# A change to a kernel

A Trainium2 kernel in raw Bass. Each change is traced through the code before it is run; then its result is given, and at the end why.

## The inputs

From the reference program:

~~~python
kernel_name = 'mk_conv_preact_d4_conv_nhwc1024_f3d105'
~~~

The reference program's inputs, by name, type and shape:

~~~text
x: float32 [4, 16, 16, 1024]
L0_conv_Wq: float32 [1024, 1024]
L0_conv_Wk: float32 [1024, 256]
L0_conv_Wv: float32 [1024, 256]
L0_conv_q_gamma: float32 [1024]
L0_conv_q_beta: float32 [1024]
L0_conv_q_mean: float32 [1024]
L0_conv_q_var: float32 [1024]
L0_conv_v_gamma: float32 [256]
L0_conv_v_beta: float32 [256]
L0_conv_v_mean: float32 [256]
L0_conv_v_var: float32 [256]
L0_conv_rel_pos_emb: float32 [31, 31, 256, 1]
L1_conv_Wq_lb: float32 [8, 64, 1024]
L1_conv_Wk_lb: float32 [8, 64, 1024]
L1_conv_Wv_lb: float32 [8, 64, 1024]
L1_conv_Wq_la: float32 [8, 64, 1024]
L1_conv_Wk_la: float32 [8, 64, 1024]
L1_conv_Wv_la: float32 [8, 64, 1024]
L1_conv_Wo: float32 [1024, 1024]
L2_conv_qkv_w: float32 [1024, 3072]
L2_conv_qkv_b: float32 [3072]
L2_conv_proj_w: float32 [1024, 1024]
L2_conv_proj_b: float32 [1024]
L2_conv_rel_pos_h: float32 [111, 64]
L2_conv_rel_pos_w: float32 [55, 64]
L3_conv_filters: float32 [3, 3, 1, 1]
L3_conv_core0: float32 [32, 4]
L3_conv_core1: float32 [64, 64]
L3_conv_core2: float32 [64, 64]
L3_conv_core3: float32 [4, 32]
L3_conv_bias: float32 [1024]
~~~

## The kernel

This version passes the check below. Parts that the changes do not touch are left out, as marked.

~~~python
from contextlib import ExitStack
import numpy as np
import concourse.bass as bass
from concourse import mybir
F32 = mybir.dt.float32
F32R = mybir.dt.float32r
BF16 = mybir.dt.bfloat16
ALU = mybir.AluOpType
ACT = mybir.ActivationFunctionType
AX = mybir.AxisListType.X
P = 128
B = 4
SIDE = 16
N = SIDE * SIDE
T = B * N
C = 1024
CK = C // P
HALF = 512
# ... lines 19 to 21 left out
GROUP = 32
GN_EPS = 1e-5
BN_EPS = 1e-3
OUT_MODES = (4, 8, 8, 4)
RANK = 8
TT = 3 * 32
DY = 23
KROWS = 112
HB0 = 2 * 12
# ... lines 31 to 35 left out
        self.sem, self.n = sem, 0
    def up(self, ins, k=1):
        self.n += k
        ins.then_inc(self.sem, k)
        return self.n
def build(nc, A, out):
    outer = ExitStack()
    with outer:
        names = [0]
        def sem(name):
            names[0] += 1
            return outer.enter_context(nc.semaphore(f"{name}_{names[0]}"))
        def sb(ctx, name, shape, dt=F32):
            names[0] += 1
            return ctx.enter_context(nc.sbuf_tensor(f"{name}_{names[0]}", shape, dt))
# ... lines 51 to 67 stand in the diff
        r2c = sb(outer, "r2c", [TT, 4])
        weights = outer.enter_context(ExitStack())
        w_raw = sb(weights, "w_raw", [P, 2, HALF])
        w_hi = sb(weights, "w_hi", [P, 2, HALF], F32R)
        w_lo = sb(weights, "w_lo", [P, 2, HALF], F32R)
        zeros = sb(weights, "zeros", [P, HALF])
        w_landed = [sem("w_landed0"), sem("w_landed1")]
        w_hi_done = sem("w_hi_done")
        w_ready = sem("w_ready")
        w_used = sem("w_used")
        consts_in = sem("consts_in")
        x_in = [sem(f"x_in{c}") for c in range(CK)]
        def w_load(sp, n, s, waits):
            if waits:
# ... lines 82 to 94 stand in the diff
            pool.wait_ge(w_hi_done, n + 1)
            pool.tensor_tensor(w_lo[:, s, :], w_raw[:, s, :], w_hi[:, s, :].bitcast(F32),
                               ALU.subtract).then_inc(w_ready, 1)
        def w_splits(pool, n0, n1):
            with pool.Fori(n0 // 2, n1 // 2) as i:
                for s in range(2):
                    w_split(pool, i, s, True)
        def chunk_product(n, slot, cc, c, rhs_hi, rhs_lo, banks, first, last, ready=None, used=True,
                          first_bank=None):
            if cc == 0:
                nc.tensor.wait_ge(w_ready, n + 1)
# ... lines 106 to 109 left out
            for k, h in passes:
# ... lines 111 to 113 left out
                m = nc.tensor.matmul(PS[:, banks[h], :], wt[:, slot, w], x[:, c, h * HALF:h * HALF + HALF],
# ... lines 115 to 117 left out
            if cc == 3 and used:
                m.then_inc(w_used, 1)
            return m
        def block_product(n, rhs_hi, rhs_lo, banks, chunks=range(CK), used=True, first_bank=None):
            for c in chunks:
# ... lines 123 to 135 stand in the diff
            def __init__(self, batches):
                self.batches = batches
# ... lines 138 to 147 stand in the diff
                self.hi = sem("xh_ready")
                self.lo = sem("xl_ready")
                self.steps = Count(self.step)
            def chunk_stats(self, c, images=range(B)):
                for b in images:
                    src = xT[:, bass.ds(c, 1), b * N:(b + 1) * N].rearrange("p a n -> p (a n)")
                    dst = bst[:, bass.ds(c * B + b, 1), :].rearrange("p a n -> p (a n)")
                    last = nc.vector.bn_stats(dst, src)
                return last
            def aggregate(self, chunks, stats):
# ... lines 158 to 194 stand in the diff
                eng.wait_ge(self.coef, i + 1)
                if c >= 2:
                    eng.wait_ge(self.hi, c - 1)
                    eng.wait_ge(self.lo, c - 1)
# ... lines 199 to 205 stand in the diff
                        last = nc.vector.tensor_scalar(dst, src, scale, shift, ALU.mult, ALU.add)
                last.then_inc(done, 1)
            def on_vector(self, xh, xl, ytmp, after, flush=(), begin=0, wait_for_first=None):
                for c in range(begin, CK):
                    self.y(nc.vector, c, (0, 1), ytmp, self.y_dve)
                    if c == 0 and wait_for_first:
                        wait_for_first()
                    if c > begin and c - 1 not in flush:
                        self.rest(c - 1, xh, xl, ytmp)
                    if c in flush or c == CK - 1:
                        self.rest(c, xh, xl, ytmp)
                    after(c)
            def rest(self, c, xh, xl, ytmp):
                nc.vector.wait_ge(self.y_dve, c + 1)
                nc.vector.wait_ge(self.hi, c + 1)
                nc.vector.tensor_tensor(xl[:, c, :], ytmp[:, c % 2, :], xh[:, c, :].bitcast(F32),
                                        ALU.subtract).then_inc(self.lo, 1)
            def head(self, c, xh, ytmp):
                nc.scalar.wait_ge(self.y_dve, c + 1)
                nc.scalar.wait_ge(self.y_act, c + 1)
                nc.scalar.activation(xh[:, c, :], ytmp[:, c % 2, :], ACT.Copy).then_inc(self.hi, 1)
            def on_scalar(self, xh, ytmp, begin=0):
                for c0, c1 in self.batches:
                    for c in range(max(c0, begin), c1):
                        self.y(nc.scalar, c, (2, 3), ytmp, self.y_act)
                        if c > max(c0, begin, 1):
# ... lines 232 to 270 stand in the diff
        VT = sb(keep, "VT", [P, 2, T])
        ks = sb(keep, "ks", [P, B, 2, N])
        ET = sb(keep, "ET", [P, 2, 961])
        et_in = sem("et_in")
        with ExitStack() as ctx:
            xh = sb(ctx, "xh", [P, CK, T], F32R)
            xl = sb(ctx, "xl", [P, CK, T], F32R)
            ytmp = sb(ctx, "ytmp", [P, 2, T])
            qT = sb(ctx, "qT", [P, 2, T])
            KT = sb(ctx, "KT", [P, 2, T])
            bns = sb(ctx, "bns", [P, 4, 10])
            kmax = sb(ctx, "kmax", [P, B, 2])
            ksum = sb(ctx, "ksum", [P, B, 2])
# ... lines 284 to 292 stand in the diff
            q_placed = sem("q_placed")
            k_tr = sem("k_tr")
            k_max = sem("k_max")
            k_exp = sem("k_exp")
            k_rec = sem("k_rec")
            k_soft = sem("k_soft")
# ... lines 299 to 311 stand in the diff
                    nc.gpsimd.memset(neghalf[:, :], -0.5).then_inc(memset_done, 1)
                    pool.wait_ge(memset_done, 2)
# ... lines 314 to 360 stand in the diff
                                                AX, ALU.max, negate=True).then_inc(k_max, 1)
                        dve.wait_ge(k_exp, b + 1)
                        nc.vector.reciprocal(krec[:, b, :], ksum[:, b, :]).then_inc(k_rec, 1)
                        dve.wait_ge(k_rec, b + 1)
                        for jp in range(2):
                            last = nc.vector.tensor_scalar(ks[:, b, jp, :], ks[:, b, jp, :], krec[:, b, jp:jp + 1],
                                                           None, ALU.mult)
                        last.then_inc(k_soft, 1)
                    def place_q(jp):
                        for k in range(4):
                            j2, ph = k // 2, k % 2
                            dve.wait_ge(q_tr, 4 * jp + k + 1)
                            for bank in range(2):
                                for h2 in range(2):
                                    src = PS[64 * h2:64 * h2 + 64, 4 + bank, :].rearrange("p (c y x) -> p c y x", c=4, x=SIDE)
                                    dst = Qs[64 * j2:64 * j2 + 64, bass.ds(jp, 1), :]\
                                        .rearrange("p a (x y g h) -> p (a g) y x h", x=SIDE, y=SIDE, h=2)[
                                            :, 4 * bank:4 * bank + 4, 8 * ph:8 * ph + 8, :, h2]
                                    last = nc.vector.tensor_copy(dst, src)
                            last.then_inc(q_placed, 1)
                    for jp in range(2):
                        for b in (2 * jp, 2 * jp + 1):
                            soft_k(b)
# ... lines 384 to 403 stand in the diff
                                                       scale=bns[:, 2, 8 + i:9 + i])
                        else:
                            dst = dst.rearrange("p (b j t) -> p b t j", b=B, j=4)
                            src = src.rearrange("p (b t j) -> p b t j", b=B, j=4)
                            ins = nc.scalar.activation(dst, src, ACT.Copy)
                        ins.then_inc(vk_evac, 1)
                    def exp_k(b):
                        act.wait_ge(k_max, b + 1)
                        for jp in range(2):
                            last = nc.scalar.activation(ks[:, b, jp, :], PS[:, 6 + b % 2, jp * N:jp * N + N], ACT.Exp,
                                                        bias=kmax[:, b, jp:jp + 1], accum_out=ksum[:, b, jp:jp + 1])
                        last.then_inc(k_exp, 1)
                    def evac_q(jp):
                        for k in range(4):
                            n = 4 * jp + k
                            at = 2 * (k % 2)
                            act.wait_ge(w_used, 2 * n + 10)
                            nc.scalar.activation(qT[:, k % 2, :], PS[:, at:at + 2, :].rearrange("p a n -> p (a n)"),
                                                 ACT.Identity, bias=bns[:, 3, bass.ds(n, 1)],
                                                 scale=bns[:, 2, bass.ds(n, 1)]).then_inc(q_evac, 1)
                    for jp in range(2):
                        for b in (2 * jp, 2 * jp + 1):
                            exp_k(b)
# ... lines 427 to 443 stand in the diff
                                src = KT[:, mc, b * N + jp * P:b * N + jp * P + P]
                                m = nc.tensor.transpose(PS[:, 6 + b % 2, jp * N + mc * P:jp * N + mc * P + P], src, ident[:, :])
                        m.then_inc(k_tr, 1)
                    def transpose_q(n, k):
                        pe.wait_ge(q_evac, n + 1)
                        pe.wait_ge(q_placed, n + 1)
                        for tt in range(8):
# ... lines 451 to 469 stand in the diff
            G = sb(ctx, "G", [P, 2, 8, DY * SIDE])
            A2 = sb(ctx, "A2", [P, 4, 8, N])
            c0 = sb(ctx, "c0", [TT, 8, 4, 4])
            c1 = sb(ctx, "c1", [TT, 8, 2, 8])
            c2 = sb(ctx, "c2", [TT, 8, 8, 8])
            c3 = sb(ctx, "c3", [TT, 8, 4, 4])
            term = sb(ctx, "term", [TT, HALF])
            total = sb(ctx, "total", [TT, HALF])
# ... lines 478 to 516 left out
            def next_stats(eng, i):
                b, vt, nh = groups[i][1]
                evacuated(eng, i)
                chunks = (4 * nh + vt, 4 * nh + 2 + vt)
                for c in chunks:
                    norms[1].chunk_stats(c, (b,)).then_inc(norms[1].stats, 1)
# ... lines 523 to 535 stand in the diff
                    if e != name:
                        continue
                    bank = PS[:, bank_of[i], :]
                    eng.wait_ge(pe_group, i + 1)
                    if kind == "G":
# ... lines 541 to 543 left out
                        dst, src = G[:, u % 2, xi, :], bank[:, 0:DY * SIDE]
# ... lines 545 to 551 left out
                    elif kind == "A":
# ... lines 553 to 557 left out
                        ins = nc.vector.tensor_tensor(v, bank.rearrange("p (x y g) -> p x y g", x=4, y=8), v, ALU.add)
                    else:
                        b, vt, nh = d
                        v = xT[:, :, b * N:(b + 1) * N].rearrange("p (h v) n -> p v h n", v=2)[:, vt, 2 * nh:2 * nh + 2, :]
                        ins = nc.vector.tensor_tensor(v, bank.rearrange("p (h n) -> p h n", h=2), v, ALU.add)
# ... lines 563 to 572 left out
            with nc.Block() as block:
                @block.sync
                def _(sp):
                    sp.dma_start(c0[:, :, :, :].rearrange("p a b c -> p (a b c)"), A["c0"].partition_broadcast(TT)).then_inc(cores_in, 16)
                    sp.dma_start(c3[:, :, :, :].rearrange("p a b c -> p (a b c)"), A["c3"].partition_broadcast(TT)).then_inc(cores_in, 16)
# ... lines 578 to 626 left out
                def _(pe):
                    pe.wait_ge(et_in, 16)
                    for i, (kind, d, _) in enumerate(groups):
# ... lines 630 to 647 left out
                        elif kind == "A":
# ... lines 649 to 651 left out
                            for xi in range(4):
                                m = nc.tensor.transpose(bank[:, xi * P:xi * P + P], A2[:, u, 4 * xg + xi, mc * P:mc * P + P], ident[:, :])
                        else:
                            b, vt, nh = d
                            if b == vt == nh == 0:
                                pe.wait_ge(dve_evac, 24 + 16)
                            for mc in range(2):
                                m = nc.tensor.matmul(bank, VT[:, mc, b * N + vt * P:b * N + vt * P + P],
# ... lines 660 to 669 stand in the diff
    chunk_product, block_product, block_pair = g["chunk_product"], g["block_product"], g["block_pair"]
    norm = norms[layer]
    masked = layer == 1
    n0 = HB0 if masked else HB0 + HB1
    per_pass = 16 if masked else 8
    n1 = n0 + (HB1 if masked else HB2)
    PJ, S, PT, O = (0, 1), 2, 4, 6
# ... lines 677 to 684 left out
        at, r = 0, []
# ... lines 686 to 692 left out
    with ExitStack() as ctx:
        xh = sb(ctx, "xh", [P, CK, T], F32R)
        xl = sb(ctx, "xl", [P, CK, T], F32R)
        ytmp = sb(ctx, "ytmp", [P, 2, T])
# ... lines 697 to 720 left out
        q_evac = sem("q_evac")
# ... lines 722 to 768 left out
        with nc.Block() as block:
# ... lines 770 to 787 left out
            def _(act):
# ... lines 789 to 802 left out
                def step(j, ahead, more):
# ... lines 804 to 813 left out
                    def evac_k(half):
                        bank, part = k_banks(more)[half], slice(half * HALF, half * HALF + HALF)
                        if half:
                            act.wait_ge(w_used, n + 4)
# ... lines 818 to 849 left out
            def _(dve):
                nc.vector.memset(nmax[:, :, :], 0.0).then_inc(sum_done, 2)
                nc.vector.memset(psum_[:, :, :], 0.0).then_inc(o_ready, 1)
                def last_stats():
                    if masked:
                        for c in (5, 7):
                            norm.chunk_stats(c, (B - 1,)).then_inc(norm.stats, 1)
                    else:
                        norm.chunk_stats(7).then_inc(norm.stats, 1)
# ... lines 859 to 870 stand in the diff
                        nc.vector.memset(t[64:P, 0, :].bitcast(F32), 0.0)
                        nc.vector.memset(t[0:64, 1, :].bitcast(F32), 0.0).then_inc(zeroed, 1)
                norm.on_vector(xh, xl, ytmp, after, flush=(0,), wait_for_first=last_stats)
                if not masked:
                    dve.wait_ge(zeroed, 1)
                    nc.vector.tensor_scalar(kb[:, :], bias[:, 8:16], SCALE, None, ALU.mult).then_inc(kb_ready, 1)
                def evac_v(j, used, bank):
                    for half in range(2):
                        part = slice(half * HALF, half * HALF + HALF)
                        if bank == 0 and half == 0:
                            dve.wait_ge(v_half, j)
                        else:
                            dve.wait_ge(w_used, used)
# ... lines 884 to 889 left out
                def evac_o(j, half, grp):
# ... lines 891 to 899 left out
                    nc.vector.tensor_copy(hi, src).then_inc(o_hi, 1)
                    dve.wait_ge(o_hi, 2 * j + grp + 1)
                    nc.vector.tensor_tensor(lo, src, hi.bitcast(F32), ALU.subtract).then_inc(o_ready, 1)
                def take_q(j, n, ahead=None):
                    dve.wait_ge(q_evac, j + 1)
# ... lines 905 to 970 left out
                def out_pass(half):
                    base = 2 + CK * half
                    n = pass_block(half)
                    def sums(o, s):
                        x = xT[:, bass.ds(o, 1), :]
                        if masked:
                            dve.wait_ge(w_used, n + 2 * o + 2)
# ... lines 978 to 980 left out
                        else:
                            dve.wait_ge(w_used, n + o + 1)
                            x = x.rearrange("p a n -> p (a n)")
                            src = PS[:, sum_banks(half, s)[0]:sum_banks(half, s)[1] + 1, :].rearrange("p a n -> p (a n)")
                            if half:
                                ins = nc.vector.scalar_tensor_tensor(x, src, bias[:, bass.ds(o + 24, 1)], x, ALU.add, ALU.add)
                            else:
                                ins = nc.vector.tensor_tensor(x, src, x, ALU.add)
                            ins.then_inc(sum_done, 1)
                    def stats(o):
                        dve.wait_ge(sum_done, base + o + 1)
                        nxt.chunk_stats(o).then_inc(nxt.stats, 1)
                    nxt = norms[layer + 1]
# ... lines 994 to 997 left out
                    else:
                        with dve.Fori(0, CK // 2 - 1) as i:
                            for s in range(2):
# ... lines 1001 to 1024 stand in the diff
                    b, hh = u // 2, u % 2
                    for qt, (lo, hi) in enumerate(spans(ahead)):
                        at = qt * N
                        qs, ks = slice(b * N + qt * P, b * N + qt * P + P), slice(b * N + lo, b * N + hi)
                        if not masked:
                            m = nc.tensor.matmul(PS[:, S + u % 2, at + lo:at + hi], q[:, hh, qs], k[:, hh, ks],
                                                 start=True, stop=True)
                        else:
                            for i, (x, y) in enumerate(((qh, kh), (qh, kl), (ql, kh))):
# ... lines 1034 to 1140 left out
                def out_pass(half):
                    pe.wait_ge(o_ready, 8 * half + 9)
                    n = pass_block(half)
                    def out_block(o, s, begin=0):
                        pe.wait_ge(sum_done, CK * half + o + 1)
                        if half == 0 and 0 in sum_banks(half, s):
                            pe.wait_ge(q_evac, PAIRS // 2 + 1)
# ... lines 1148 to 1154 left out
                        out_block(0, 0, begin=0 if masked else 3)
                        out_block(1, 1)
                    with pe.Fori(half, CK // 2 - half) as i:
                        for s in range(2):
# ... lines 1159 to 1167 stand in the diff
def layer3(nc, A, out, outer, g):
    PS, xT, bias, ttA, ttB, r2c = (g[x] for x in ("PS", "xT", "bias", "ttA", "ttB", "r2c"))
    sem, sb, norms = (g[x] for x in ("sem", "sb", "norms"))
    norm = norms[3]
# ... lines 1172 to 1174 left out
    with ExitStack() as ctx:
        xh = sb(ctx, "xh", [P, CK, T], F32R)
        xl = sb(ctx, "xl", [P, CK, T], F32R)
        ytmp = sb(ctx, "ytmp", [P, 2, T])
# ... lines 1179 to 1205 left out
        with nc.Block() as block:
# ... lines 1207 to 1219 left out
            def _(pool):
# ... lines 1221 to 1244 left out
                for dy in range(3):
# ... lines 1246 to 1250 left out
                    if dy:
                        ins = nc.gpsimd.tensor_tensor(K[:, :, :], K[:, :, :], kt[:, :, :], ALU.add)
# ... lines 1253 to 1263 left out
            def _(act):
                def head_of_m(c):
                    for i in range(2 * c, 2 * c + 2):
                        act.wait_ge(m_done, i + 1)
                        src, hi, _ = m_views(i)
                        nc.scalar.activation(hi, src, ACT.Copy).then_inc(m_hi, 1)
# ... lines 1270 to 1296 left out
            def _(dve):
                def rest_of_m(c):
                    for i in range(2 * c, 2 * c + 2):
                        dve.wait_ge(m_hi, i + 1)
                        src, hi, lo = m_views(i)
# ... lines 1302 to 1317 stand in the diff
                def add(b):
                    for op in range(4):
                        i = 4 * b + op
                        dve.wait_ge(relu_done, i + 1)
                        x = xT[:, 2 * op:2 * op + 2, b * N:(b + 1) * N]
                        nc.vector.tensor_tensor(x, act_out[:, i % 2, :, :], x, ALU.add).then_inc(x_final, 1)
                for b in range(B):
                    for i in range(4):
                        tt, oh = i // 2, i % 2
                        dve.wait_ge(u_hi, 4 * b + i + 1)
                        nc.vector.tensor_tensor(u_view(xl, b, tt, oh), PS[:, i, :].rearrange("p (c n) -> p c n", c=4),
                                                u_view(xh, b, tt, oh).bitcast(F32), ALU.subtract).then_inc(u_lo, 1)
                    if b:
                        add(b - 1)
                add(B - 1)
# ... lines 1333 to 1342 stand in the diff
                        pe.wait_ge(m_lo, i - 3)
                    for s in range(2):
                        m = nc.tensor.matmul(PS[:, i % 4, s * 256:s * 256 + 256], BD[:, (i // 4) % 2, (2 * i + s) % QUART, :],
# ... lines 1346 to 1348 left out
                def channel_product(b):
                    if b == 0:
                        order = [(c, tt, oh) for c in range(CK) for tt in range(2) for oh in range(2)]
# ... lines 1352 to 1434 left out
    c1 = f("L3_conv_core1").reshape(8, 8, 8, 2, 4)
# ... lines 1436 to 1441 left out
    bn = [np.concatenate([cols(f(f"L0_conv_q_{x}")), cols(f(f"L0_conv_v_{x}"))], axis=1)
          for x in ("gamma", "beta", "mean", "var")]
# ... lines 1444 to 1455 left out
        "c1": np.tile(c1.transpose(1, 4, 2, 3, 0).reshape(32, P), (3, 1)),
# ... lines 1457 to 1476 left out
~~~

## The check

Each version is built for the chip and then run in the instruction-level simulator with its race detector on. The run must end, and the outputs must be finite and agree with the reference within bounds. A version can fail by a data race, a semaphore race, a deadlock, NaN or inf, wrong values, a read of memory that it has not written, or a refusal by the build. The simulator fills memory that was never written with NaN and refuses most reads of bytes that still belong to an earlier tile.

## Change 1, to the kernel above

~~~diff
--- before.py
+++ after.py
@@ -51,17 +51,17 @@
         PS = outer.enter_context(nc.psum_tensor("PS", [P, 8, HALF], F32))
         xT = sb(outer, "xT", [P, CK, T])
         ident = sb(outer, "ident", [P, P])
-        gmat = sb(outer, "gmat", [P, P])
         identb = sb(outer, "identb", [P, P], BF16)
         maskb = sb(outer, "maskb", [P, 2, P], BF16)
         bn = sb(outer, "bn", [P, 40])
         bias = sb(outer, "bias", [P, 40])
         bst = sb(outer, "bst", [P, CK * B, 6])
-        mv = sb(outer, "mv", [P, CK * B, 2])
-        sq = sb(outer, "sq", [P, CK * B])
-        gn = sb(outer, "gn", [CK * B, 4, P // GROUP])
-        gn_row = sb(outer, "gn_row", [CK * B, 2, P])
-        coef = sb(outer, "coef", [P, 2, CK * B])
+        mv = sb(outer, "mv", [P, 2, CK * B])
+        mv_t = sb(outer, "mv_t", [P, 2, CK * B])
+        gst = sb(outer, "gst", [P, 6])
+        gn = sb(outer, "gn", [P, 6])
+        gn_wide = sb(outer, "gn_wide", [P, 2, CK * B])
+        coef = sb(outer, "coef", [P, 3, 2, CK * B])
         neghalf = sb(outer, "neghalf", [P, 32])
         ttA = sb(outer, "ttA", [TT, 256], F32R)
         ttB = sb(outer, "ttB", [TT, 1024], F32R)
@@ -82,13 +82,22 @@
                 sp.wait_ge(w_ready, n - 1)
             src = A["w"][n] if isinstance(n, int) else A["w"][bass.ds(n, 1)].rearrange("a p n -> p (a n)")
             sp.dma_start(w_raw[:, s, :], src).then_inc(w_landed[s], 16)
+        def w_load_chunk(sp, c):
+            half, cols, s = c // 4, slice((c % 4) * P, (c % 4) * P + P), c % 2
+            if c >= 2:
+                sp.wait_ge(w_ready, c - 1)
+            of_v = A["w"][0:4].rearrange("(h b) p n -> h p b n", h=2)[half][:, :, cols]
+            of_k = A["w"][4:8].rearrange("(b h) p n -> h p b n", h=2)[half][:, :, cols]
+            for i, src in enumerate((of_v, of_k)):
+                dst = w_raw[:, s, 2 * P * i:2 * P * i + 2 * P].rearrange("p (b n) -> p b n", b=2)
+                sp.dma_start(dst, src).then_inc(w_landed[s], 16)
         def w_loads(sp, n0, n1):
             with sp.Fori(n0 // 2, n1 // 2) as i:
                 for s in range(2):
                     w_load(sp, 2 * i + s, s, True)
         def w_split(pool, i, s, waits):
             n = 2 * i + s
-            pool.wait_ge(w_landed[s], 16 * i + 16)
+            pool.wait_ge(w_landed[s], 32 * i + 32 if isinstance(i, int) and i < CK // 2 else 16 * i + 80)
             if waits:
                 pool.wait_ge(w_used, n - 1)
             pool.tensor_tensor(w_hi[:, s, :], w_raw[:, s, :], zeros[:, :], ALU.add).then_inc(w_hi_done, 1)
@@ -123,13 +132,11 @@
                 m = chunk_product(n + c // 4, c // 4, c % 4, c, rhs_hi, rhs_lo, banks, c == 0, c == CK - 1, used=used,
                                   first_bank=first_bank if c == CK - 1 else None)
             return m
-        def block_pair(n, rhs_hi, rhs_lo, banks_a, banks_b, ready, before, early=True):
+        def block_pair(n, rhs_hi, rhs_lo, banks_a, banks_b, ready):
             order = [(c, slot) for c in range(CK) for slot in range(2)]
-            if early:
-                for i in (5, 9):
-                    order[i], order[i + 1] = order[i + 1], order[i]
+            for i in (5, 9):
+                order[i], order[i + 1] = order[i + 1], order[i]
             for c, slot in order:
-                before(c, slot)
                 chunk_product(n + slot + 2 * (c // 4), slot, c % 4, c, rhs_hi, rhs_lo, (banks_a, banks_b)[slot],
                               c == 0, c == CK - 1, ready=None if slot else ready)
         class Norm:
@@ -138,10 +145,8 @@
                 self.stats = sem("gn_stats")
                 self.aggr = sem("gn_aggr")
                 self.step = sem("gn_step")
-                self.grouped = sem("gn_grouped")
                 self.rstd = sem("gn_rstd")
-                self.rows = sem("gn_rows")
-                self.turned = sem("gn_turned")
+                self.wide = sem("gn_wide")
                 self.coef = sem("gn_coef")
                 self.y_dve = sem("gn_y_dve")
                 self.y_act = sem("gn_y_act")
@@ -158,37 +163,32 @@
                 nc.vector.wait_ge(self.stats, stats)
                 for c in chunks:
                     for k in range(c * B, c * B + B):
-                        last = nc.vector.bn_aggr(mv[:, k, :], bst[:, k, :])
+                        last = nc.vector.bn_aggr(mv[:, :, k], bst[:, k, :])
                 last.then_inc(self.aggr, len(chunks))
-            def size(self, i):
-                c0, c1 = self.batches[i]
-                return (c1 - c0) * B, slice(c0 * B, c1 * B)
-            def squares(self, i):
-                n, ks = self.size(i)
-                nc.vector.wait_ge(self.aggr, self.batches[i][1])
-                self.steps.up(nc.vector.tensor_tensor(sq[:, ks], mv[:, ks, 0], mv[:, ks, 0], ALU.mult))
-            def variances(self, i):
+            def group_stats(self, i):
                 v, steps = nc.vector, self.steps
-                n, ks = self.size(i)
-                v.wait_ge(self.grouped, i + 1)
-                steps.up(v.tensor_copy(gn[0:n, 0, :], PS[0:n, 6, 0:4]))
+                v.wait_ge(self.aggr, self.batches[i][1])
+                steps.up(v.transpose(mv_t[:, :, :].rearrange("p a k -> p (a k)"), mv[:, :, :].rearrange("p a k -> p (a k)")))
                 v.wait_ge(self.step, steps.n)
-                steps.up(v.tensor_tensor(gn[0:n, 1, :], gn[0:n, 0, :], gn[0:n, 0, :], ALU.mult))
+                v.bn_stats(gst[:, :], mv_t[:, 0, :])
+                steps.up(v.tensor_reduce(gn[:, 2:3], mv_t[:, 1, :], AX, ALU.add))
                 v.wait_ge(self.step, steps.n)
-                steps.up(v.tensor_tensor(gn[0:n, 2, :], PS[0:n, 6, 4:8], gn[0:n, 1, :], ALU.subtract))
+                steps.up(v.bn_aggr(gn[:, 0:2], gst[:, :]))
                 v.wait_ge(self.step, steps.n)
-                steps.up(v.tensor_scalar(gn[0:n, 2, :], gn[0:n, 2, :], 0.0, GN_EPS, ALU.max, ALU.add))
-            def to_rows(self, i):
-                n, ks = self.size(i)
-                nc.vector.wait_ge(self.rstd, i + 1)
-                mean, rstd = (gn[0:n, k, :].rearrange("p (g q) -> p g q", q=1).broadcast_to([n, 4, GROUP]) for k in (0, 3))
-                nc.vector.tensor_copy(gn_row[0:n, 0, :].rearrange("p (g q) -> p g q", g=4), rstd)
-                nc.vector.scalar_tensor_tensor(gn_row[0:n, 1, :].rearrange("p (g q) -> p g q", g=4), mean, -1.0, rstd,
-                                               ALU.mult, ALU.mult).then_inc(self.rows, 1)
+                steps.up(v.tensor_scalar(gn[:, 3:4], gn[:, 2:3], 1.0 / GROUP, gn[:, 1:2], ALU.mult, ALU.add))
+                v.wait_ge(self.step, steps.n)
+                steps.up(v.tensor_scalar(gn[:, 4:5], gn[:, 3:4], 0.0, GN_EPS, ALU.max, ALU.add))
+            def power(self, i):
+                nc.gpsimd.wait_ge(self.step, 5 * i + 5)
+                nc.gpsimd.tensor_tensor(gn[:, 5:6], gn[:, 4:5], neghalf[:, 0:1], ALU.pow).then_inc(self.rstd, 1)
             def coefficients(self, i):
-                n, ks = self.size(i)
-                nc.vector.wait_ge(self.turned, i + 1)
-                nc.vector.tensor_copy(coef[:, :, ks], PS[:, 6, 8:8 + 2 * n].rearrange("p (a k) -> p a k", a=2))\
+                v = nc.vector
+                v.wait_ge(self.rstd, i + 1)
+                mean, rstd = (gn[:, k:k + 1].broadcast_to([P, CK * B]) for k in (0, 5))
+                v.tensor_copy(gn_wide[:, 0, :], rstd)
+                v.scalar_tensor_tensor(gn_wide[:, 1, :], mean, -1.0, rstd, ALU.mult, ALU.mult).then_inc(self.wide, 1)
+                v.wait_ge(self.wide, i + 1)
+                v.transpose(coef[:, i, :, :].rearrange("p a k -> p (a k)"), gn_wide[:, :, :].rearrange("p a k -> p (a k)"))\
                     .then_inc(self.coef, 1)
             def y(self, eng, c, images, ytmp, done):
                 i = next(i for i, (c0, c1) in enumerate(self.batches) if c0 <= c < c1)
@@ -199,7 +199,7 @@
                 for b in images:
                     k = c * B + b
                     dst, src = ytmp[:, c % 2, b * N:(b + 1) * N], xT[:, c, b * N:(b + 1) * N]
-                    scale, shift = coef[:, 0, k:k + 1], coef[:, 1, k:k + 1]
+                    scale, shift = coef[:, i, 0, k:k + 1], coef[:, i, 1, k:k + 1]
                     if eng is nc.scalar:
                         last = nc.scalar.activation(dst, src, ACT.Identity, bias=shift, scale=scale)
                     else:
@@ -232,39 +232,22 @@
                             self.head(c - 1, xh, ytmp)
                         if c == 0 or c == c1 - 1:
                             self.head(c, xh, ytmp)
-            def averages(self, i):
-                n, ks = self.size(i)
-                groups = gmat[:, 0:P:GROUP]
-                nc.tensor.wait_ge(self.step, 5 * i + 1)
-                nc.tensor.matmul(PS[0:n, 6, 0:4], mv[:, ks, 0], groups, start=True, stop=True)
-                nc.tensor.matmul(PS[0:n, 6, 4:8], mv[:, ks, 1], groups, start=True, stop=False)
-                nc.tensor.matmul(PS[0:n, 6, 4:8], sq[:, ks], groups, start=False, stop=True).then_inc(self.grouped, 1)
-            def turn(self, i):
-                n, ks = self.size(i)
-                nc.tensor.wait_ge(self.rows, i + 1)
-                for a in range(2):
-                    m = nc.tensor.transpose(PS[:, 6, 8 + a * n:8 + a * n + n], gn_row[0:n, a, :], ident[0:n, 0:n])
-                m.then_inc(self.turned, 1)
-            def power(self, i):
-                n, ks = self.size(i)
-                nc.gpsimd.wait_ge(self.step, 5 * i + 5)
-                nc.gpsimd.tensor_tensor(gn[0:n, 3, :], gn[0:n, 2, :], neghalf[0:n, 0:4], ALU.pow).then_inc(self.rstd, 1)
             def ready(self, c, lo):
                 if lo:
                     nc.tensor.wait_ge(self.lo, c + 1)
                 else:
                     nc.tensor.wait_ge(self.hi, c + 1)
-        norms = [Norm(((0, 4), (4, 8))), Norm(((0, 4), (4, 8))), Norm(((0, 6), (6, 8))), Norm(((0, 6), (6, 8)))]
+        norms = [Norm(((0, 1), (1, 4), (4, 8))), Norm(((0, 4), (4, 8))), Norm(((0, 6), (6, 8))), Norm(((0, 6), (6, 8)))]
         layer0(nc, A, outer, locals())
         layer12(nc, A, outer, locals(), 1)
         layer12(nc, A, outer, locals(), 2)
         weights.close()
         layer3(nc, A, out, outer, locals())
 def layer0(nc, A, outer, g):
-    PS, xT, zeros, ident, gmat, identb, maskb = (g[x] for x in ("PS", "xT", "zeros", "ident", "gmat", "identb", "maskb"))
+    PS, xT, zeros, ident, identb, maskb, mv = (g[x] for x in ("PS", "xT", "zeros", "ident", "identb", "maskb", "mv"))
     bn, bias, neghalf, ttA, ttB, r2c = (g[x] for x in ("bn", "bias", "neghalf", "ttA", "ttB", "r2c"))
     sem, sb, norms, consts_in, x_in = (g[x] for x in ("sem", "sb", "norms", "consts_in", "x_in"))
-    block_product, block_pair, w_used = g["block_product"], g["block_pair"], g["w_used"]
+    block_product, w_used, w_ready, w_hi, w_lo = (g[x] for x in ("block_product", "w_used", "w_ready", "w_hi", "w_lo"))
     norm = norms[0]
     with ExitStack() as keep:
         Qs = sb(keep, "Qs", [P, 2, B * HEADS0 * N])
@@ -284,9 +267,10 @@
             krec = sb(ctx, "krec", [P, B, 2])
             maskf = sb(ctx, "maskf", [P, 2, P])
             memset_done = sem("memset_done")
-            gn_consts = sem("gn_consts")
+            ident_in = sem("ident_in")
             bn_step = sem("bn_step")
             bn_pow = sem("bn_pow")
+            vk_done = sem("vk_done")
             vk_evac = sem("vk_evac")
             q_evac = sem("q_evac")
             q_tr = sem("q_tr")
@@ -299,13 +283,13 @@
             with nc.Block() as block:
                 @block.sync
                 def _(sp):
-                    for c in (0, 2):
-                        sp.dma_start(xT[:, c, :], A["x"][c]).then_inc(x_in[c], 16)
-                    for s in range(2):
-                        g["w_load"](sp, s, s, False)
-                    for c in (4, 6):
-                        sp.dma_start(xT[:, c, :], A["x"][c]).then_inc(x_in[c], 16)
-                    g["w_loads"](sp, 2, HB0 + 2)
+                    for c in range(CK):
+                        sp.dma_start(xT[:, c, 0:HALF], A["x"][c][:, 0:HALF]).then_inc(x_in[c], 16)
+                        if c in (0, 1):
+                            g["w_load_chunk"](sp, c)
+                    for c in range(2, CK):
+                        g["w_load_chunk"](sp, c)
+                    g["w_loads"](sp, CK, HB0 + 2)
                 @block.gpsimd
                 def _(pool):
                     nc.gpsimd.memset(zeros[:, :], 0.0).then_inc(memset_done, 1)
@@ -314,47 +298,67 @@
                     for s in range(2):
                         g["w_split"](pool, 0, s, False)
                     norm.power(0)
+                    norm.power(1)
                     pool.wait_ge(bn_step, 1)
                     nc.gpsimd.tensor_tensor(bns[:, 1, :], bns[:, 0, :], neghalf[:, 0:10], ALU.pow).then_inc(bn_pow, 1)
-                    norm.power(1)
-                    g["w_splits"](pool, 2, HB0)
+                    for c in range(2, CK):
+                        if c == 3:
+                            norm.power(2)
+                        g["w_split"](pool, c // 2, c % 2, True)
+                    g["w_splits"](pool, CK, HB0)
                 @block.vector
                 def _(dve):
                     def stats(c):
-                        dve.wait_ge(x_in[c], 16)
+                        dve.wait_ge(x_in[c], 32)
                         norm.chunk_stats(c).then_inc(norm.stats, 1)
-                    def after(c):
-                        if c == 0:
-                            dve.wait_ge(consts_in, 16 * 3)
-                            dve.wait_ge(gn_consts, 16 * 2)
-                            nc.vector.tensor_copy(identb[:, :], ident[:, :]).then_inc(q_placed, 1)
-                            nc.vector.tensor_copy(maskb[:, :, :], maskf[:, :, :])
-                            nc.vector.tensor_scalar(bns[:, 0, :], bn[:, 30:40], BN_EPS, None, ALU.add).then_inc(bn_step, 1)
-                        if c < 4:
-                            stats(c + 4)
-                        if c == 3:
-                            norm.aggregate(range(4, CK), CK)
-                            norm.squares(1)
-                            norm.variances(1)
-                            norm.to_rows(1)
-                            norm.coefficients(1)
-                        if c == 4:
-                            dve.wait_ge(bn_pow, 1)
-                            nc.vector.tensor_tensor(bns[:, 2, :], bns[:, 1, :], bn[:, 0:10], ALU.mult).then_inc(bn_step, 1)
-                        if c == 5:
-                            dve.wait_ge(bn_step, 2)
-                            nc.vector.tensor_tensor(bns[:, 3, :], bn[:, 20:30], bns[:, 2, :], ALU.mult).then_inc(bn_step, 1)
-                        if c == 6:
-                            dve.wait_ge(bn_step, 3)
-                            nc.vector.tensor_tensor(bns[:, 3, :], bn[:, 10:20], bns[:, 3, :], ALU.subtract).then_inc(bn_step, 1)
-                    for c in range(4):
-                        stats(c)
-                    norm.aggregate(range(4), 4)
-                    norm.squares(0)
-                    norm.variances(0)
-                    norm.to_rows(0)
+                    def y(c):
+                        norm.y(nc.vector, c, (0, 1), ytmp, norm.y_dve)
+                    def rest(c):
+                        norm.rest(c, xh, xl, ytmp)
+                    nc.vector.memset(mv[:, :, :], 0.0)
+                    stats(0)
+                    norm.aggregate((0,), 1)
+                    norm.group_stats(0)
+                    stats(1)
                     norm.coefficients(0)
-                    norm.on_vector(xh, xl, ytmp, after, flush=(3,))
+                    y(0)
+                    stats(2)
+                    stats(3)
+                    norm.aggregate(range(1, 4), 4)
+                    norm.group_stats(1)
+                    rest(0)
+                    norm.coefficients(1)
+                    y(1)
+                    dve.wait_ge(consts_in, 16 * 3)
+                    dve.wait_ge(ident_in, 16)
+                    nc.vector.tensor_scalar(bns[:, 0, :], bn[:, 30:40], BN_EPS, None, ALU.add).then_inc(bn_step, 1)
+                    rest(1)
+                    y(2)
+                    nc.vector.tensor_copy(identb[:, :], ident[:, :]).then_inc(q_placed, 1)
+                    nc.vector.tensor_copy(maskb[:, :, :], maskf[:, :, :])
+                    stats(4)
+                    rest(2)
+                    y(3)
+                    stats(5)
+                    rest(3)
+                    stats(6)
+                    stats(7)
+                    norm.aggregate(range(4, CK), CK)
+                    norm.group_stats(2)
+                    dve.wait_ge(bn_pow, 1)
+                    nc.vector.tensor_tensor(bns[:, 2, :], bns[:, 1, :], bn[:, 0:10], ALU.mult).then_inc(bn_step, 1)
+                    norm.coefficients(2)
+                    y(4)
+                    rest(4)
+                    dve.wait_ge(bn_step, 2)
+                    nc.vector.tensor_tensor(bns[:, 3, :], bn[:, 20:30], bns[:, 2, :], ALU.mult).then_inc(bn_step, 1)
+                    y(5)
+                    rest(5)
+                    dve.wait_ge(bn_step, 3)
+                    nc.vector.tensor_tensor(bns[:, 3, :], bn[:, 10:20], bns[:, 3, :], ALU.subtract).then_inc(bn_step, 1)
+                    for c in (6, 7):
+                        y(c)
+                        rest(c)
                     def soft_k(b):
                         dve.wait_ge(k_tr, b + 1)
                         nc.vector.tensor_reduce(kmax[:, b, :], PS[:, 6 + b % 2, :].rearrange("p (j m) -> p j m", j=2),
@@ -384,20 +388,19 @@
                         place_q(jp)
                 @block.scalar
                 def _(act):
-                    for c in (1, 3):
-                        act.dma_start(xT[:, c, :], A["x"][c]).then_inc(x_in[c], 16)
-                    act.dma_start(ident[:, :], A["ident"]).then_inc(gn_consts, 16)
-                    act.dma_start(gmat[:, :], A["gmat"]).then_inc(gn_consts, 16)
-                    for c in (5, 7):
-                        act.dma_start(xT[:, c, :], A["x"][c]).then_inc(x_in[c], 16)
+                    for c in range(CK):
+                        act.dma_start(xT[:, c, HALF:T], A["x"][c][:, HALF:T]).then_inc(x_in[c], 16)
+                    act.dma_start(ident[:, :], A["ident"]).then_inc(ident_in, 16)
                     act.dma_start(maskf[:, :, :], A["mask"].rearrange("a p n -> p a n")).then_inc(consts_in, 16)
                     act.dma_start(bn[:, :], A["bn"]).then_inc(consts_in, 16)
                     act.dma_start(bias[:, :], A["bias"]).then_inc(consts_in, 16)
                     act.dma_start(ET[:, :, :], A["emb"]).then_inc(et_in, 16)
-                    norm.on_scalar(xh, ytmp)
+                    for c in range(CK):
+                        norm.y(nc.scalar, c, (2, 3), ytmp, norm.y_act)
+                        norm.head(c, xh, ytmp)
                     act.wait_ge(bn_step, 4)
-                    for i, (dst, at) in enumerate(((VT[:, 0, :], 0), (VT[:, 1, :], 2), (KT[:, 0, :], 0), (KT[:, 1, :], 2))):
-                        act.wait_ge(w_used, (3, 4, 6, 8)[i])
+                    for i, (dst, at) in enumerate(((VT[:, 0, :], 0), (VT[:, 1, :], 2), (KT[:, 0, :], 4), (KT[:, 1, :], 6))):
+                        act.wait_ge(vk_done, i + 1)
                         src = PS[:, at:at + 2, :].rearrange("p a n -> p (a n)")
                         if i < 2:
                             ins = nc.scalar.activation(dst, src, ACT.Identity, bias=bns[:, 3, 8 + i:9 + i],
@@ -427,17 +430,24 @@
                         evac_q(jp)
                 @block.tensor
                 def _(pe):
-                    def before(c, slot):
-                        if (c, slot) == (4, 0):
-                            norm.averages(1)
-                            norm.turn(1)
-                    pe.wait_ge(gn_consts, 16 * 2)
-                    norm.averages(0)
-                    norm.turn(0)
-                    block_pair(0, xh, xl, (0, 1), (2, 3), norm.ready, before, early=False)
-                    for i in range(2, 4):
-                        pe.wait_ge(vk_evac, i - 1)
-                        block_product(2 * i, xh, xl, (2 * (i % 2), 2 * (i % 2) + 1))
+                    def vk_chunk(c):
+                        pe.wait_ge(w_ready, c + 1)
+                        tasks = [(k, blk, h) for k in range(3) for blk in range(4) for h in range(2)]
+                        if c == CK - 1:
+                            tasks.sort(key=lambda x: x[1])
+                        for k, blk, h in tasks:
+                            wt, x = ((w_hi, xh), (w_lo, xh), (w_hi, xl))[k]
+                            if blk == h == 0 and k != 1:
+                                norm.ready(c, k == 2)
+                            m = nc.tensor.matmul(PS[:, 2 * blk + h, :], wt[:, c % 2, blk * P:blk * P + P],
+                                                 x[:, c, h * HALF:h * HALF + HALF],
+                                                 start=c == 0 and k == 0, stop=c == CK - 1 and k == 2)
+                            if c == CK - 1 and (k, h) == (2, 1):
+                                m.then_inc(vk_done, 1)
+                        if c < CK - 1:
+                            m.then_inc(w_used, 1)
+                    for c in range(CK):
+                        vk_chunk(c)
                     def transpose_k(b):
                         for jp in range(2):
                             for mc in range(2):
@@ -451,19 +461,22 @@
                             m = nc.tensor.transpose(PS[:, 4 + tt // 4, (tt % 4) * P:(tt % 4) * P + P],
                                                     qT[:, k % 2, tt * P:tt * P + P], ident[:, :])
                         m.then_inc(q_tr, 1)
-                    pe.wait_ge(vk_evac, 4)
-                    for jp in range(2):
-                        if jp:
-                            pe.wait_ge(k_exp, 2)
-                        for b in (2 * jp, 2 * jp + 1):
-                            transpose_k(b)
-                        for k in range(4):
-                            n = 4 * jp + k
-                            if n >= 2:
-                                pe.wait_ge(q_evac, n - 1)
-                            block_product(8 + 2 * n, xh, xl, (2 * (k % 2), 2 * (k % 2) + 1))
-                            if n >= 1:
-                                transpose_q(n - 1, (k - 1) % 4)
+                    for n in range(8):
+                        jp, k = n // 4, n % 4
+                        if n < 2:
+                            pe.wait_ge(vk_evac, n + 1)
+                        else:
+                            pe.wait_ge(q_evac, n - 1)
+                        block_product(8 + 2 * n, xh, xl, (2 * (k % 2), 2 * (k % 2) + 1))
+                        if k == 0:
+                            if jp:
+                                pe.wait_ge(k_exp, 2)
+                            else:
+                                pe.wait_ge(vk_evac, 4)
+                            for b in (2 * jp, 2 * jp + 1):
+                                transpose_k(b)
+                        if n >= 1:
+                            transpose_q(n - 1, (k - 1) % 4)
                     transpose_q(7, 3)
         with ExitStack() as ctx:
             AT = sb(ctx, "AT", [P, 2, B * HEADS0 * N])
@@ -523,13 +536,9 @@
                 if b == B - 1:
                     norms[1].aggregate(chunks, 8 * (2 * nh + vt + 1))
                 k = i - (len(groups) - 16)
-                if k == 7:
-                    norms[1].squares(0)
-                if k == 9:
-                    norms[1].variances(0)
-                if k == 10:
-                    norms[1].to_rows(0)
-                if k == 12:
+                if k == 8:
+                    norms[1].group_stats(0)
+                if k == 11:
                     norms[1].coefficients(0)
             def read_out(eng, name):
                 for i, (kind, d, e) in enumerate(groups):
@@ -660,10 +669,6 @@
                                                      AT[:, mc, b * C + nh * HALF:b * C + nh * HALF + HALF],
                                                      start=mc == 0, stop=mc == 1)
                         m.then_inc(pe_group, 1)
-                        if kind == "Y" and i == len(groups) - 6:
-                            norms[1].averages(0)
-                        if kind == "Y" and i == len(groups) - 4:
-                            norms[1].turn(0)
 def layer12(nc, A, outer, g, layer):
     PS, xT, ident, identb, maskb, bias = (g[x] for x in ("PS", "xT", "ident", "identb", "maskb", "bias"))
     sem, sb, norms, w_used = (g[x] for x in ("sem", "sb", "norms", "w_used"))
@@ -859,12 +864,8 @@
                 def after(c):
                     if c == 0:
                         norm.aggregate(*(((5, 7), 32) if masked else ((6, 7), CK)))
-                        norm.squares(1)
+                        norm.group_stats(1)
                     if c == 1:
-                        norm.variances(1)
-                    if c == 2:
-                        norm.to_rows(1)
-                    if c == 3:
                         norm.coefficients(1)
                     if c in (4, 5) and masked:
                         t = (qh, ql)[c - 4]
@@ -1001,24 +1002,17 @@
                                 sums(2 * i + s, s)
                                 stats(2 * i + s)
                         nxt.aggregate(range(6), 6)
-                        nxt.squares(0)
+                        nxt.group_stats(0)
                         sums(6, 0)
-                        nxt.variances(0)
                         stats(6)
-                        nxt.to_rows(0)
+                        nxt.coefficients(0)
                         sums(7, 1)
-                        nxt.coefficients(0)
                         dve.wait_ge(sum_done, base + CK)
                 evac_v(0, n0 + 3, S)
                 pairs(dve, take_q, step, out_pass)
             @block.tensor
             def _(pe):
-                def before(c, slot):
-                    if (c, slot) == (0, 1):
-                        norm.averages(1)
-                    if (c, slot) == (3, 0):
-                        norm.turn(1)
-                block_pair(n0, xh, xl, (S, S + 1), PJ, norm.ready, before)
+                block_pair(n0, xh, xl, (S, S + 1), PJ, norm.ready)
                 if not masked:
                     pe.wait_ge(tables_in, 48)
                 def scores(j, u, ahead):
@@ -1159,9 +1153,7 @@
                             out_block(2 * i + s, s)
                     if half:
                         out_block(6, 0)
-                        norms[layer + 1].averages(0)
                         out_block(7, 1)
-                        norms[layer + 1].turn(0)
                     if half == 0:
                         pe.wait_ge(sum_done, 2 + CK)
                 pairs(pe, take_q, step, out_pass)
@@ -1302,16 +1294,12 @@
                         nc.vector.tensor_tensor(lo, src, hi.bitcast(F32), ALU.subtract).then_inc(m_lo, 1)
                 norm.chunk_stats(7).then_inc(norm.stats, 1)
                 norm.aggregate((6, 7), CK)
-                norm.squares(1)
+                norm.group_stats(1)
                 for c in range(CK):
                     if c == CK - 1:
                         norm.y(nc.vector, 0, (0, 1), ytmp, norm.y_dve)
                     rest_of_m(c)
                     if c == 0:
-                        norm.variances(1)
-                    if c == 1:
-                        norm.to_rows(1)
-                    if c == 3:
                         norm.coefficients(1)
                 norm.rest(0, xh, xl, ytmp)
                 norm.on_vector(xh, xl, ytmp, lambda c: None, begin=1)
@@ -1333,10 +1321,6 @@
             @block.tensor
             def _(pe):
                 for i in range(16):
-                    if i == 1:
-                        norm.averages(1)
-                    if i == 6:
-                        norm.turn(1)
                     if i % 4 == 0:
                         pe.wait_ge(bd_ready, i // 4 + 1)
                     if i >= 4:
~~~

### Trace

1. Hunks in order.
- Buffers: `gmat`, `sq` and `gn_row` go. `mv` becomes [P,2,32]. `mv_t`, `gst` and `gn_wide` are new, `gn` is [P,6], `coef` is [P,3,2,32].
- `w_load_chunk` is added with two DMAs per slot. The wait in `w_split` becomes 32i+32 or 16i+80.
- `block_pair` loses `before` and `early`.
- Norm: `grouped`, `rows` and `turned` go and `wide` comes. The group statistics move from PE and PSUM bank 6 to VectorE transposes. `y` reads `coef[:, i]`. `norms[0]` has three batches.
- Layer 0 unpack, semaphores `ident_in` and `vk_done`, split x loads on sync and scalar, a new pool order, a new vector order, and a new scalar prologue.
- Layer 0 tensor: `vk_chunk` over all 8 banks replaces `block_pair` plus two `block_product` calls. The q loop is reordered.
- Layer 0's second block, layers 1 and 2, and layer 3: calls to the removed steps go, and `group_stats` and `coefficients` stand in their place.

2. Group mathematics. Does the 32x32 transpose give per-group statistics? The Trainium skill's VectorE page says the DVE transpose works in independent 32x32 blocks. `mv_t[32g+k, a, p]` is then `mv[32g+p, a, k]`. `bn_stats` over 32 means, `bn_aggr`, and the variance sum times 1/32 plus `gn[:,1:2]` give the group variance. `gn_wide` transposed puts the value for k into column k on every channel of group g. The arithmetic holds.

3. Are all bytes of `mv` written before the first transpose? `nc.vector.memset(mv[:, :, :], 0.0)` comes first. `aggregate((0,), 1)` then waits `stats >= 1`, raised by a `bn_stats` issued later on the same FIFO engine. The memset is therefore ordered before `bn_aggr` and the transpose.

4. Step counts. `group_stats` raises `step` five times: transpose, reduce, `bn_aggr`, and two `tensor_scalar`. `power(i)` waits 5i+5, which is 5, 10, 15. The `aggr` totals are 1, 4, 8, matching `batches[i][1]`. Could `gn[:, 4:5]` be overwritten while the pool reads it? `coefficients(0)` waits `rstd >= 1` before `group_stats(1)`, and the same holds between 1 and 2. `gn_wide` is rewritten only after `y` has waited for `coef`.

5. Input loads. Each `x_in[c]` gets 16 from sync and 16 from scalar, and `stats` waits 32, the full sum. For `w_landed[s]`, two DMAs add 32 per chunk. Trips c=0, 2, 4, 6 leave slot 0 at 128. `w_split` with i=0..3 waits 32, 64, 96, 128. The loop form at i=4 waits 16*4+80=144, which is 128+16. Reuse of `w_raw` at c=2 waits `w_ready >= 1`, after split 0 has read it.

6. Weight placement. The old `block_pair` used n + slot + 2*(c//4), so V entries are (half, block), and `"(h b) p n"` agrees. The old K blocks used 4,5 and 6,7, so `"(b h) p n"` agrees.

7. Prologue cycles. Pool: splits 0 and 1, powers 0 and 1, `bn_step`, split 2 (needs `w_used >= 1`), power 2, split 3. PE chunk 0 needs `w_ready >= 1` and `hi`, `lo >= 1`. `rest(0)` needs `hi >= 1` from `head(0)`, which needs `y(0)` from both engines. `y(2)` follows `rest(1)`. `group_stats(2)` needs nothing from PE. The prologue runs.

8. `ident` on PE. Its old direct wait on `gn_consts` is gone. `transpose_k(0)` follows `pe.wait_ge(vk_evac, 4)`; scalar raises that after `bn_step >= 4`, and vector raises `bn_step` after `dve.wait_ge(ident_in, 16)`. The read is ordered through that chain.

9. `w_used` count in `vk_chunk`. The only increment is
`if c < CK - 1: m.then_inc(w_used, 1)`.
Trips c=0..6 raise it to 7. At c=7 the tasks are sorted by block, and the k=2, h=1 matmul of each block raises `vk_done`, four times in all, but `w_used` is not raised. Before the change, `block_pair` raised it 4 times and the two `block_product` calls 2 each, so V and K left it at 8. Does any waiter still assume 8?

10. Weight splits. Split n waits `w_used >= n - 1`. n=8 needs 7, which is met. Product 8 then raises it to 8, which lets split 9 run. Product 9 raises it to 9 for split 10. Each split from n=9 on is now one product later than before, so the double buffering is lost but the chain advances. The last, n=23, needs 22: product 22 gives 7+15=22. Nothing stops here.

11. `evac_q`, outside the hunks, still has `act.wait_ge(w_used, 2 * n + 10)`. `block_product(8 + 2n)` raises `w_used` at c=3 and c=7, so after q block n it stands at 7+2(n+1)=2n+9.
- n=0: scalar wants 10. Block 0 leaves 9. Block 1 waits `vk_evac >= 2`, not `q_evac`, and its first half gives 10, so the evacuation runs one half-block late.
- n=3: it wants 16. Block 3 leaves 15. Block 4 waits `q_evac >= 3`, which n=2 supplies (it wanted 14, given by the first half of block 3). The first half of block 4 gives 16.
- n=4: scalar first does `exp_k(2)` and `exp_k(3)`, fed by `transpose_k` after block 4, then wants 18, given in block 5.
- n=6: it wants 22, given by the first half of block 7, which waits `q_evac >= 6`. That was met when n=5 found 20 in block 6.
- n=7: it wants 24. After block 7 the count is 7+16=23.

12. What could supply the missing increment? PE goes on from block 7 to `transpose_q(6, 2)`, satisfied by `q_evac >= 7`, then to `transpose_q(7, 3)`, which starts with `pe.wait_ge(q_evac, n + 1)`, that is 8. `q_evac` 8 comes from scalar's n=7 activation, which waits for `w_used` 24. The printed increments of `w_used` are only `chunk_product` and `vk_chunk`, both on PE and in program order. Later products lie behind the blocked wait. The old total, 8+16=24, met the wait exactly, so no other source is implied. Vector also stops in `place_q(1)` at `q_tr >= 8`.

13. Remaining places. `vk_done` is raised in block order 0..3, and scalar waits i+1 for banks 0, 2, 4, 6, so the evacuation order agrees. In layer 0's second block, k==7 aggregates the last `nh == 0` chunks if the left-out order has `nh` outermost, and `group_stats(0)` follows at k==8. Layers 1 to 3 keep five steps per batch for the pool's powers, whose calls are left out. No earlier failure appears there.

14. Weighing. The loads, statistics and prologue close. The certain fault is the missing `w_used` increment at c=7: scalar waits for 24 at 23, and PE waits for scalar's `q_evac` 8. It holds on every schedule and inside the first block, before any output. The forecast is a hang at the last q evacuation of layer 0.

Verdict before the run: it deadlocks (chance of passing: 3 in 100).

### Result

The version deadlocked.

~~~text
DeadlockException: Deadlock detected!
simulate(): machine quiescent with 10 timeline(s) still parked — deadlock:
  Core 0: PE waits for ACT, ACT waits for PE.
  The program has branches, so an instruction said to be still to come may never run.
  Core 0: PE is stuck at I-1279 (EventSemaphore, just before kernel.py:461): q_evac_97 (Sem161) is 7 and must be >= 8. ACT I-563 (Activation, kernel.py:424) would add 1, but ACT is stuck at it.
  Core 0: ACT is stuck at I-563 (Activation, kernel.py:424): w_used_26 (Sem104) is 23 and must be >= 24. PE I-3479 (Matmult, kernel.py:123) would add 1, but comes 250 instructions after I-1279, where PE is stuck; 83 more instructions would add to it.
  Core 0: SP is stuck at I-1300 (EventSemaphore, just before kernel.py:585): barrier_Pool_Activation_PE_DVE_SP_release (Sem97) is 0 and must be >= 1. PL I-1303 (EventSemaphore) would add 4, but comes 1 instruction after I-1302, where PL is stuck; 4 more instructions would add to it.
  Core 0: PL is stuck at I-1302 (EventSemaphore): barrier_Pool_Activation_PE_DVE_SP_gather (Sem96) is 1 and must be >= 4. SP I-2126 (Drain, just after kernel.py:580) would a
~~~

## Trying a fix

Trace steps 9, 11 and 12 found this: chunk 7 of `vk_chunk` never raises `w_used`. So ACT's n=7 activation sees 23 of 24, and PE's `transpose_q(7, 3)` sees `q_evac` 7 of 8. The repair has to restore V and K's total of 8.

~~~diff
--- before.py
+++ after.py
@@ -401,5 +401,8 @@
                     act.wait_ge(bn_step, 4)
                     for i, (dst, at) in enumerate(((VT[:, 0, :], 0), (VT[:, 1, :], 2), (KT[:, 0, :], 4), (KT[:, 1, :], 6))):
-                        act.wait_ge(vk_done, i + 1)
+                        if i < 3:
+                            act.wait_ge(vk_done, i + 1)
+                        else:
+                            act.wait_ge(w_used, CK)
                         src = PS[:, at:at + 2, :].rearrange("p a n -> p (a n)")
                         if i < 2:
@@ -443,8 +446,7 @@
                                                  x[:, c, h * HALF:h * HALF + HALF],
                                                  start=c == 0 and k == 0, stop=c == CK - 1 and k == 2)
-                            if c == CK - 1 and (k, h) == (2, 1):
+                            if c == CK - 1 and (k, h) == (2, 1) and blk < 3:
                                 m.then_inc(vk_done, 1)
-                        if c < CK - 1:
-                            m.then_inc(w_used, 1)
+                        m.then_inc(w_used, 1)
                     for c in range(CK):
                         vk_chunk(c)
~~~

The last sorted matmul of chunk 7, block 3 with k=2 and h=1, now raises `w_used` to 8, and ACT waits on that for the last K block. No matmul carries two increments. Block 7 then ends at 24, and layers 1 and 2 again start from the total their absolute waits expect. `vk_done` ends at 3, all its waiters need. The remaining risk is a fault in the new statistics of later layers, which the hang hid. Chance of passing: 88 in 100.

The patched version passed the check.

The pass confirms that with a total of 8 after V and K the layer 0 block ends, and that the hang hid no later fault the check can see; the patched version was not run on a chip. The patch cures the fault and gives up nothing of the change: `vk_done` still releases the first three evacuations. Lowering `2 * n + 10` alone would leave the count one short for the splits and for the absolute waits of layers 1 and 2.

## Why change 1 failed

A wait must be reachable by increments that are not queued behind it; this follows from the code and the message. Before the change every product of layer 0, V and K included, raised `w_used` through `chunk_product`, so the count kept step with the product number that the absolute waits use. A chip would hang too: the Trainium skill's page "Debugging Trainium Hangs" lists unsatisfiable semaphore waits as a cause.

The trace in hindsight. Steps 9, 11 and 12 decided it, and they hold.

Step 4 is false in layer 3: "`gn_wide` is rewritten only after `y` has waited for `coef`". There `coefficients(1)` runs at c == 0, while the first vector `norm.y` comes at c == CK - 1; `coefficients(0)` ran in layer 2. What orders the two there is likely the barrier between blocks. The patched version has the same lines.

Step 13 rested on the left-out order of `groups` and left-out `power` calls. The pass leaves no simulator fault in the loads, statistics and prologue closed by steps 2 to 8; it does not settle them on a chip.

To carry over. When a product loop is rewritten to signal completion on a new semaphore, recount the old semaphore's total and hold it against every unchanged absolute wait, above all the last one, where no later increment can make up a missing one.
